# A change to a kernel

A Trainium2 kernel in Tile. Each change is traced through the code before it is run; then its result is given, and at the end why.

## The inputs

The reference program's inputs, by name, type and shape:

~~~text
L0_attn_u: float32 [2, 1024, 128]
L0_attn_W_in: float32 [772, 128]
L0_attn_conv_w: float32 [512, 4]
L0_attn_conv_b: float32 [512]
L0_attn_dt_bias: float32 [4]
L0_attn_A_log: float32 [4]
L0_attn_D: float32 [4]
L0_attn_norm_weight: float32 [256]
L0_attn_W_out: float32 [128, 256]
L0_ffn_w1: float32 [8, 128, 64]
L0_ffn_b1: float32 [8, 64]
L0_ffn_w2: float32 [8, 64, 128]
L0_ffn_b2: float32 [8, 128]
L0_ffn_centroids: float32 [8, 128]
L0_ffn_w_route: float32 [8, 128]
L1_attn_Wq: float32 [128, 128]
L1_attn_Wk: float32 [128, 128]
L1_attn_Wv: float32 [128, 128]
L1_attn_Wb: float32 [128]
L1_attn_ln_g: float32 [128]
L1_attn_ln_b: float32 [128]
L1_ffn_router_w: float32 [8, 128]
L1_ffn_experts_bias: float32 [8]
L1_ffn_w1: float32 [8, 128, 256]
L1_ffn_w3: float32 [8, 128, 256]
L1_ffn_w2: float32 [8, 256, 128]
L1_ffn_sw1: float32 [1, 128, 256]
L1_ffn_sw3: float32 [1, 128, 256]
L1_ffn_sw2: float32 [1, 256, 128]
L2_attn_ln_g: float32 [128]
L2_attn_ln_b: float32 [128]
L2_attn_w_qkv: float32 [128, 384]
L2_attn_b_qkv: float32 [384]
L2_attn_w_gate: float32 [128, 128]
L2_attn_b_gate: float32 [128]
L2_attn_w_proj: float32 [128, 128]
L2_attn_b_proj: float32 [128]
L2_ffn_norm1_w: float32 [128]
L2_ffn_Wq: float32 [128, 128]
L2_ffn_Wk: float32 [128, 32]
L2_ffn_Wv: float32 [128, 32]
L2_ffn_Wo: float32 [128, 128]
L2_ffn_norm2_w: float32 [128]
L2_ffn_router_w: float32 [128, 8]
L2_ffn_router_b: float32 [8]
L2_ffn_W1: float32 [8, 128, 512]
L2_ffn_b1: float32 [8, 512]
L2_ffn_W2: float32 [8, 128, 512]
L2_ffn_b2: float32 [8, 512]
L2_ffn_W3: float32 [8, 512, 128]
L2_ffn_b3: float32 [8, 128]
L3_attn_norm_w: float32 [128]
L3_attn_op_w: float32 [128, 128]
L3_attn_op_b: float32 [128]
L3_attn_f_in_w: float32 [514, 64]
L3_attn_f_conv_w: float32 [384, 4]
L3_attn_f_conv_b: float32 [384]
L3_attn_f_dt_bias: float32 [2]
L3_attn_f_A_log: float32 [2]
L3_attn_f_D: float32 [2]
L3_attn_f_gnorm_w: float32 [128]
L3_attn_f_outp_w: float32 [64, 128]
L3_attn_b_in_w: float32 [514, 64]
L3_attn_b_conv_w: float32 [384, 4]
L3_attn_b_conv_b: float32 [384]
L3_attn_b_dt_bias: float32 [2]
L3_attn_b_A_log: float32 [2]
L3_attn_b_D: float32 [2]
L3_attn_b_gnorm_w: float32 [128]
L3_attn_b_outp_w: float32 [64, 128]
L3_ffn_router_w: float32 [16, 128]
L3_ffn_router_bias: float32 [16]
L3_ffn_up_proj: float32 [16, 128, 64]
L3_ffn_gate_proj: float32 [16, 128, 64]
L3_ffn_down_proj: float32 [16, 64, 128]
L3_ffn_sh_gate: float32 [128, 128]
L3_ffn_sh_up: float32 [128, 128]
L3_ffn_sh_down: float32 [128, 128]
~~~

## The kernel

This version passes the check below. Parts that the changes do not touch are left out, as marked.

~~~python
from contextlib import ExitStack
import numpy as np
import concourse.bacc as bacc
import concourse.bass as bass
import concourse.tile as tile
from concourse import mybir
from concourse.bass_utils import run_bass_kernel_spmd
F32 = mybir.dt.float32
F32R = mybir.dt.float32r
I32 = mybir.dt.int32
AF = mybir.ActivationFunctionType
ALU = mybir.AluOpType
AX = mybir.AxisListType
PSUM = bass.MemoryType.PSUM
DRAM = bass.MemoryType.DRAM
P = 128
NB, SEQ = 2, 1024
T = NB * SEQ
NT = T // P
TPB = SEQ // P
G = 4
NG = NT // G
LATE = [b * NG // NB + n for n in range(NG // NB) for b in range(NB)]
BIG = 1e30
def blocks_of(rows, E):
    return (2 * T + E * (rows - 1)) // rows
MOST = max(r // P * blocks_of(r, E) for r, E in ((P, 8), (2 * P, 8), (P, 16)))
class Pack:
    def __init__(self):
        self.parts, self.at, self.n = [], {}, 0
    def add(self, name, a):
        a = np.asarray(a)
        rows, dims = a.shape[0], a.shape[1:]
        flat = np.zeros((P, int(np.prod(dims))), np.float32)
        flat[:rows] = a.reshape(rows, -1)
        self.at[name] = (rows, self.n, dims)
# ... lines 37 to 40 left out
class View:
    def __init__(self, t, pack):
        self.t, self.at = t, pack.at
    def __getitem__(self, name):
        rows, off, dims = self.at[name]
        n = int(np.prod(dims))
        ap = self.t[:rows, off : off + n]
# ... lines 48 to 126 left out
def pack_l2(i):
# ... lines 128 to 136 left out
    half = P // 2
    theta = f(1.0) / f(10000.0) ** (np.arange(half, dtype=f) / f(half))
    ang = np.arange(SEQ, dtype=f)[:, None] * theta[None, :].astype(f)
    ang = ang.astype(f).reshape(TPB, P, half).transpose(1, 0, 2)
# ... lines 141 to 173 left out
def pack_l3(i):
# ... lines 175 to 182 left out
    for d in "fb":
        k.add(d + "cb", per_channel(i[f"L3_attn_{d}_conv_b"], 3))
        for n in ("dt_bias", "A_log"):
            k.add(d + n, rows_to_all(i[f"L3_attn_{d}_{n}"]))
# ... lines 187 to 211 left out
class Kern:
    def __init__(self, tc, c):
        self.tc, self.nc, self.c = tc, tc.nc, c
        self.turn = 0
    def copy(self, out, in_):
        self.turn += 1
        if self.turn % 2:
            self.nc.scalar.copy(out, in_)
        else:
            self.nc.vector.tensor_copy(out, in_)
    def mm(self, out, lhsT, rhs, start=True, stop=True):
        self.nc.tensor.matmul(out, lhsT=lhsT, rhs=rhs, start=start, stop=stop)
    def to_feature_major(self, ps, src, dst, g):
        pt = ps.tile([P, G, P], F32, name="tp", tag="ps")
        for j in range(G):
            self.nc.tensor.transpose(pt[:, j, :], src(g * G + j), self.c["ident"])
        self.copy(dst[:, g * G * P : (g + 1) * G * P], pt.rearrange("p a b -> p (a b)"))
    def rsqrt(self, out, in_, mul, eps):
        nc = self.nc
# ... lines 231 to 237 stand in the diff
        for j in range(n):
# ... lines 239 to 249 stand in the diff
        for j in range(G):
            i = g * G + j
            self.nc.vector.tensor_scalar(xn[:, i, :], x[:, i, :], mv[:, j, 0:1], rs[:, j : j + 1], ALU.subtract, ALU.mult)
        if xs is not None:
            keep_rows(self, xs, xn, g)
        self.to_feature_major(ps, lambda i: xn[:, i, :], self.xT, g)
        self.mean_squares(self.ms[:, g * G : (g + 1) * G], mv, rs)
    def sumsq(self, pool, out, in_):
        junk = pool.tile([P, in_.free_size()], F32, name="junk", tag="junk", bufs=2)
        self.nc.scalar.activation(junk, in_, AF.Square, accum_out=out)
    def softplus(self, pool, out, x, shape):
        nc = self.nc
        t = lambda n: pool.tile(shape, F32, name="sp" + n, tag="sp" + n)
        e, s, s2, q = t("e"), t("s"), t("s2"), t("q")
        nc.vector.scalar_tensor_tensor(e, x, -1.0, x, ALU.mult, ALU.min)
        nc.scalar.activation(e, e, AF.Exp)
        nc.vector.tensor_scalar_add(s, e, 2.0)
        nc.vector.reciprocal(s, s)
        nc.vector.tensor_mul(s, s, e)
        nc.vector.tensor_mul(s2, s, s)
        nc.vector.tensor_scalar_mul(q, s2, 1.0 / 17.0)
        for k in (15, 13, 11, 9, 7, 5, 3):
            nc.vector.scalar_tensor_tensor(q, q, 1.0 / k, s2, ALU.add, ALU.mult)
        nc.vector.scalar_tensor_tensor(q, q, 1.0, s, ALU.add, ALU.mult)
        nc.vector.tensor_scalar_max(out, x, 0.0)
        nc.vector.scalar_tensor_tensor(out, q, 2.0, out, ALU.mult, ALU.add)
    def top2(self, pool, lg, E):
# ... lines 277 to 280 left out
        for n in range(2):
# ... lines 282 to 289 left out
            if n == 0:
                rest = pool.tile(big, F32, name="rrest", tag="rrest")
                nc.vector.scalar_tensor_tensor(rest, hot, -3e38, cur, ALU.mult, ALU.add)
# ... lines 293 to 304 left out
    def logits(self, pool, ps, xT, w, bias, E):
        pl = ps.tile([P, NT, E], F32, name="plg", tag="ps")
        for i in range(NT):
            self.mm(pl[:, i, :], xT[:, i * P : (i + 1) * P], w)
# ... lines 309 to 311 left out
    def add_scaled(self, acc, i, out, w):
        self.nc.vector.scalar_tensor_tensor(acc[:, i, :], out, w, acc[:, i, :], ALU.mult, ALU.add)
class StateSpace:
    def __init__(self, K, pool, ps, parts):
        self.K, self.pool, self.ps, self.parts = K, pool, ps, parts
        for k, m in enumerate(parts):
            m["state"], m["halo"], m["front"], m["key"] = {}, {}, {}, k
    def steps(self, dt):
        K, pool, ps, parts = self.K, self.pool, self.ps, self.parts
# ... lines 321 to 334 left out
        for k, m in enumerate(parts):
            na = tile(f"na{k}", [P, H])
            nc.scalar.activation(na, m["A_log"], AF.Exp)
            nc.vector.scalar_tensor_tensor(dA[:, k], dt[:, k], -1.0, na.unsqueeze(1).to_broadcast([P, NT, H]), ALU.mult, ALU.mult)
# ... lines 339 to 343 left out
    def stacked(self, units):
        K, ps = self.K, self.ps
        nc = K.nc
        W = G * P
        made = []
        for m, b, n in units:
            nx = m["H"] // 2
            tile = lambda name, shape, bufs=2: self.pool.tile(shape, F32, name="u" + name, tag="u" + name, bufs=bufs)
            xs, sz = tile("xs", [P, nx + 2, W]), tile("sz", [P, nx, W])
# ... lines 353 to 355 left out
            made.append((m, xs, sz, [X[:, b, l0 + near : l0 + near + W], X[:, b, l0 + far : l0 + far + W]]))
            m["front"][b, n] = xs, sz
        for k in range(nx + 2):
            for m, xs, sz, cols in made:
# ... lines 360 to 362 left out
                nc.scalar.activation(xs[:, k, :], px, AF.Silu, bias=m["cb"][:, k : k + 1])
        for k in range(nx):
            banks = []
            for m, xs, sz, cols in made:
# ... lines 367 to 369 left out
            for (m, xs, sz, cols), pz in zip(made, banks):
                nc.scalar.activation(sz[:, k, :], pz, AF.Silu)
    def front(self, units, busy=False):
        nc, K, ps = self.K.nc, self.K, self.ps
        pool = nc.vector if busy else nc.gpsimd
        W = G * P
        tl = lambda a, j: a[:, j * P : (j + 1) * P]
        made = []
        for m, b, n in units:
            nx = m["H"] // 2
            tile = lambda name, shape, bufs=2: self.pool.tile(shape, F32, name="u" + name, tag="u" + name, bufs=bufs)
            xr, xs, sz = tile("xr", [P, nx + 2, W + 3]), tile("xs", [P, nx + 2, W]), tile("sz", [P, nx, W])
# ... lines 382 to 386 left out
            made.append((m, xr, xs, sz, slice(self.start(m, b, n) * P, (self.start(m, b, n) + G) * P)))
            m["front"][b, n] = xs, sz
        for k in range(nx + 2):
            banks = []
            for m, xr, xs, sz, cols in made:
                banks.append(ps.tile([P, W], F32, name="px", tag="ps"))
                K.mm(banks[-1], tl(m["wx"], k), m["xT"][:, cols])
            for (m, xr, xs, sz, cols), px in zip(made, banks):
                base = 0 if m["back"] else 3
                nc.scalar.activation(xs[:, k, :], px, AF.Identity, bias=m["cb"][:, k : k + 1], scale=m["cw"][:, k, 3:4])
                K.copy(xr[:, k, base : base + W], px)
                for t in range(3):
                    at = 3 - t if m["back"] else t
                    nc.vector.scalar_tensor_tensor(xs[:, k, :], xr[:, k, at : at + W], m["cw"][:, k, t : t + 1], xs[:, k, :], ALU.mult, ALU.add)
                nc.scalar.activation(xs[:, k, :], xs[:, k, :], AF.Silu)
        for (m, b, n), (_, xr, _, _, _) in zip(units, made):
# ... lines 403 to 406 left out
        for k in range(nx):
            banks = []
            for m, xr, xs, sz, cols in made:
                banks.append(ps.tile([P, W], F32, name="pz", tag="ps"))
                K.mm(banks[-1], tl(m["wz"], k), m["xT"][:, cols])
            for (m, xr, xs, sz, cols), pz in zip(made, banks):
# ... lines 413 to 416 left out
    def unit(self, m, b, n, busy=False):
        K, ps = self.K, self.ps
# ... lines 419 to 423 left out
        xs, sz = m["front"].pop((b, n))
        four = [P, G, P]
        W = G * P
        tile = lambda name, shape, bufs=2: self.pool.tile(shape, F32, name="u" + name, tag="u" + name, bufs=bufs)
        bank = lambda name, shape=[P, W]: ps.tile(shape, F32, name=name, tag="ps")
# ... lines 429 to 449 left out
        for k in range(nx + 1):
            pt = bank("pt", four)
            for j in range(G):
                nc.tensor.transpose(pt[:, j, :], tl(xs[:, k, :], j), c["ident"])
# ... lines 454 to 459 left out
        for j in range(G):
            K.mm(pcb[:, j, :], tl(xs[:, nx, :], j), tl(xs[:, nx + 1, :], j))
# ... lines 462 to 469 left out
        for a, j in enumerate(order):
# ... lines 471 to 476 left out
            for k in range(nx):
# ... lines 478 to 480 left out
                for h in range(2):
                    half = slice(64 * h, 64 * h + 64)
                    nc.vector.scalar_tensor_tensor(new[:, k, half], state[:, k, half], m["dec"][:, i0 + j, 2 * k + h : 2 * k + h + 1], pst[:, k, half], ALU.mult, ALU.add)
# ... lines 484 to 488 left out
        for k in range(nx):
            py = bank("py")
            for j in range(G):
                for h in range(2):
                    half = slice(64 * h, 64 * h + 64)
                    K.mm(py[half, j * P : (j + 1) * P], xdt[:, k, j, half], E[:, j, 2 * k + h, :])
            nc.vector.scalar_tensor_tensor(y[:, k, :], xs[:, k, :], m["D"][:, k : k + 1], py, ALU.mult, ALU.add)
            live = [(j, st) for j, st in states if st is not None]
            pi = bank("pi")
            for j, st in live:
                K.mm(tl(pi, j), st[:, k, :], tl(xs[:, nx + 1, :], j))
            at = slice(min(j for j, _ in live) * P, (max(j for j, _ in live) + 1) * P)
            t = tile("t", [P, W])
            nc.vector.tensor_mul(t[:, at], pi[:, at], eA[:, k, at])
            pool.tensor_add(y[:, k, at], y[:, k, at], t[:, at])
            pool.tensor_mul(y[:, k, :], y[:, k, :], sz[:, k, :])
            nc.scalar.activation(sq[k], y[:, k, :], AF.Square)
        for j in range(G):
            for k in range(nx):
                K.mm(pss[:, j : j + 1], tl(sq[k], j), c["ones"][:, :1], k == 0, k == nx - 1)
        r = tile("r", [P, G])
        K.rsqrt(r, pss, 1.0 / (P * nx), 1e-5)
        po = bank("pyo", four)
        for j in range(G):
            for k in range(nx):
                K.mm(po[:, j, :], tl(y[:, k, :], j), m["wo"][:, k, :], k == 0, k == nx - 1)
        for j in range(G):
# ... lines 516 to 522 stand in the diff
        pf = es.enter_context(tc.tile_pool(name="f0", bufs=1))
        sa = es.enter_context(tc.tile_pool(name="sa0", bufs=5, space=PSUM))
        sf = es.enter_context(tc.tile_pool(name="sf0", bufs=3, space=PSUM))
        for g in range(NG):
            K.norm(g, sf)
        cs = pf.tile([8, 1], F32, name="cs")
        cn = pf.tile([8, P], F32, name="cn")
        nc.scalar.activation(cn, w["cent"], AF.Square, accum_out=cs)
        nc.scalar.activation(cs, cs, AF.Sqrt)
        nc.vector.tensor_scalar_max(cs, cs, 1e-12)
        nc.vector.reciprocal(cs, cs)
        nc.vector.tensor_scalar_mul(cn, w["cent"], cs)
        pcn = sf.tile([P, 8], F32, name="pcn", tag="ps")
        K.mm(pcn, cn, c["ident"][:8, :8])
        wr = pf.tile([P, 20], F32, name="wr")
        nc.vector.tensor_copy(wr[:, :8], pcn)
        nc.vector.tensor_copy(wr[:, 8:16], w["wr"])
        nc.vector.tensor_copy(wr[:, 16:], w["wdt"])
        pl = sf.tile([P, NT, 20], F32, name="pl", tag="ps")
        for i in range(NT):
            K.mm(pl[:, i, :], xT[:, i * P : (i + 1) * P], wr)
# ... lines 544 to 552 left out
        m = dict(H=4, back=False, xT=xT, wz=w["wz"], wx=w["wx"], cw=w["cw"], cb=w["cb"], dt_bias=w["dt_bias"], A_log=w["A_log"], D=w["D"], wo=wo, out=out)
# ... lines 554 to 558 left out
        nc.vector.tensor_scalar_mul(rn, K.ms, float(P))
# ... lines 560 to 566 left out
        (m1, _), (m2, _) = K.top2(pf, lg, 8)
# ... lines 568 to 585 left out
        nc.vector.scalar_tensor_tensor(b2, high.bitcast(F32), e["blow"], e["b2"], ALU.mult, ALU.add)
# ... lines 587 to 591 left out
        for g in LATE:
            pt = sf.tile([32, G, P], F32, name="pgt", tag="ps")
            for j in range(G):
                K.mm(pt[:, j, :], gates4[:, g * G + j, :], c["ident"])
            gT, high = (pf.tile([32, G, P], F32R, name=n, bufs=2) for n in ("gT", "gTh"))
            nc.scalar.copy(high, pt)
            nc.vector.scalar_tensor_tensor(gT, high.bitcast(F32), e["glow"], pt, ALU.mult, ALU.add)
            hT = pf.tile([P, 4, 512], F32, name="hT", bufs=2)
            for k in range(4):
                ph = sf.tile([P, 512], F32, name="ph", tag="ps")
                K.mm(ph, e["w1"][:, k * P : (k + 1) * P], xT[:, g * 512 : (g + 1) * 512])
                nc.scalar.activation(hT[:, k, :], ph, AF.Gelu, bias=e["b1"][:, k : k + 1])
                pg = sf.tile([P, 512], F32, name="pg", tag="ps")
                K.mm(pg, spread[:, k * P : (k + 1) * P], gT.rearrange("p a b -> p (a b)"))
                nc.vector.tensor_mul(hT[:, k, :], hT[:, k, :], pg)
            po = sf.tile([P, G, P], F32, name="po", tag="ps")
            for j in range(G):
                for k in range(4):
                    K.mm(po[:, j, :], hT[:, k, j * P : (j + 1) * P], e["w2"][:, k, :], k == 0, False)
                K.mm(po[:, j, :], gT[:, j, :], b2, False, True)
            acc = pf.tile([P, G, P], F32, name="acc", bufs=2)
# ... lines 613 to 619 stand in the diff
    with ExitStack() as es:
        pa = es.enter_context(tc.tile_pool(name="a1", bufs=1))
        pg = es.enter_context(tc.tile_pool(name="g1", bufs=1))
        pf = es.enter_context(tc.tile_pool(name="f1", bufs=1))
        sa = es.enter_context(tc.tile_pool(name="sa1", bufs=4, space=PSUM))
        sf = es.enter_context(tc.tile_pool(name="sf1", bufs=4, space=PSUM))
        with tc.tile_pool(name="r1", bufs=1) as pr:
            (m1, h1), (m2, h2) = K.top2(pr, K.logits(pr, sf, xT, w["wr"], w["br"], 8), 8)
            d = Dispatch(K, pf, pr, sf, h1, h2, 8, P, inp["lists"])
            w12 = K.pair_softmax(pf, m1, m2)
        pe = es.enter_context(tc.tile_pool(name="e1", bufs=1))
        loaded = {}
        def load_rows(n0):
            loaded[n0] = pf.tile([P, 2, P], F32, name="xb", bufs=3)
            for n in range(n0, min(n0 + 2, d.n)):
                d.load(loaded[n0][:, n - n0, :], n)
        def block(n0):
            if n0 == 0:
                load_rows(0)
                load_rows(2)
            if n0 + 4 < d.n:
                load_rows(n0 + 4)
            pair = range(n0, min(n0 + 2, d.n))
            m = len(pair)
            xb = loaded.pop(n0)
            tw = []
            for n in pair:
                tw.append(pf.tile([P, 768], F32, name="tw", bufs=4))
                d.weights(tw[-1], n, inp["rows"])
            pt = sf.tile([P, 2, P], F32, name="pxb", tag="ps")[:, :m, :]
            for r in range(m):
                nc.tensor.transpose(pt[:, r, :], xb[:, r, :], c["ident"])
            xbT = pf.tile([P, 2, P], F32, name="xbT", bufs=2)[:, :m, :]
            K.copy(xbT, pt)
            pgt = sf.tile([P, 2, 2, P], F32, name="pgb", tag="ps")[:, :m]
            put = sf.tile([P, 2, 2, P], F32, name="pub", tag="ps")[:, :m]
            for r in range(m):
                for k in range(2):
                    K.mm(pgt[:, r, k, :], tw[r][:, k * P : (k + 1) * P], xbT[:, r, :])
                    K.mm(put[:, r, k, :], tw[r][:, 256 + k * P : 256 + (k + 1) * P], xbT[:, r, :])
            hb = pf.tile([P, 2, 2, P], F32, name="hb", bufs=2)[:, :m]
            sg = pf.tile([P, 2, 2, P], F32, name="sgb", bufs=2)[:, :m]
            nc.scalar.activation(sg, pgt, AF.Silu)
            nc.vector.tensor_mul(hb, sg, put)
            po = sf.tile([P, 2, P], F32, name="pob", tag="ps")[:, :m, :]
            for r in range(m):
                for k in range(2):
                    K.mm(po[:, r, :], hb[:, r, k, :], tw[r][:, 512 + k * P : 512 + (k + 1) * P], k == 0, k == 1)
            yb = pf.tile([P, 2, P], F32, name="yb", bufs=4)[:, :m, :]
            K.copy(yb, po)
            for r, n in enumerate(pair):
                d.store(yb[:, r, :], n)
# ... lines 672 to 674 left out
        nc.sync.dma_start(t13[:, 0, :], inp["sw1"][0])
        nc.sync.dma_start(t13[:, 1, :], inp["sw3"][0])
        nc.sync.dma_start(t2, inp["sw2"][0].rearrange("(k p) m -> p k m", p=P))
        def shared(g):
            rhs = xT[:, g * 512 : (g + 1) * 512]
            hT = pe.tile([P, 2, 512], F32, name="hT")
            for k in range(2):
                pgt = sf.tile([P, 512], F32, name="pgt", tag="ps")
                put = sf.tile([P, 512], F32, name="put", tag="ps")
# ... lines 684 to 688 left out
            po = sf.tile(four, F32, name="po", tag="ps")
# ... lines 690 to 696 left out
        def delta(g):
# ... lines 698 to 702 left out
            for j in range(G):
                i = g * G + j
                pk = sa.tile([P, 257], F32, name="pk", tag="ps")
                K.mm(pk, xT[:, i * P : (i + 1) * P], w["wkvb"])
# ... lines 707 to 720 left out
            K.mm(pq, w["wq"], xT[:, g * 512 : (g + 1) * 512])
            nc.scalar.mul(flat(grp(qT, g)), pq, float(P) ** -0.5)
            kT, kbT = tmp("kT"), tmp("kbT")
            for src, dst in ((kg, kT), (kb, kbT)):
                pt = sa.tile(four, F32, name="pkt", tag="ps")
                for j in range(G):
                    nc.tensor.transpose(pt[:, j, :], src[:, j, :], c["ident"])
# ... lines 728 to 789 left out
                K.mm(po, AT[:, i, :], u, t == 0, True)
                nc.scalar.copy(o[:, i, :], po)
                if t < TPB - 1:
                    psn = sa.tile([P, P], F32, name="pS", tag="ps")
                    K.mm(psn, kn[:, i, :], u)
                    Sn = pg.tile([P, P], F32, name="S", tag="S", bufs=4)
                    if t == 0:
                        nc.vector.tensor_copy(Sn, psn)
                    else:
                        nc.vector.tensor_add(Sn, S[b], psn)
                    S[b] = Sn
        def close(g):
            mv, rs = K.moments(pg, lambda j: o[:, g * G + j, :], G, 1e-5, "lo")
            for j in range(G):
                i = g * G + j
                nc.vector.tensor_scalar(o[:, i, :], o[:, i, :], mv[:, j, 0:1], rs[:, j : j + 1], ALU.subtract, ALU.mult)
            nc.gpsimd.tensor_mul(grp(o, g), grp(o, g), w["g"].unsqueeze(1).to_broadcast(four))
# ... lines 807 to 821 stand in the diff
            scan(t)
        for g in LATE[NB:]:
            close(g)
        for g in range(NG):
            shared(g)
# ... lines 827 to 832 stand in the diff
def layer2(K, x, xn, xT, w, inp):
    nc, tc, c = K.nc, K.tc, K.c
    four = [P, G, P]
    flat = lambda a: a.rearrange("p a b -> p (a b)")
    with ExitStack() as es:
        keep = es.enter_context(tc.tile_pool(name="k2", bufs=1))
        s = keep.tile([P, NT, P], F32, name="s")
        h = keep.tile([P, NT, P], F32, name="h")
        with ExitStack() as e1:
            pf = e1.enter_context(tc.tile_pool(name="f2", bufs=1))
            seqs = [Attention(K, pf, xn, w, h, b) for b in range(NB)]
            ms = K.ms
            with tc.tile_pool(name="sn2", bufs=8, space=PSUM) as sn, tc.tile_pool(name="p2", bufs=1) as pp:
                n1 = w["n1"].rearrange("p (f two) -> p f two", two=2)
                turn = {}
                for n, a in (("cos", 0), ("sin", 0), ("cos", 1), ("sin", 1)):
                    turn[n, a] = pp.tile([P, TPB, 64], F32, name=f"{n}{a}")
                    nc.gpsimd.tensor_mul(turn[n, a], w[n], n1[:, :, a].unsqueeze(1).to_broadcast([P, TPB, 64]))
                for a in seqs:
                    a.prepare(pp, sn, ms, turn)
            pl = e1.enter_context(tc.tile_pool(name="l2", bufs=1))
            for a in seqs:
                a.loop = pl
            with tc.manual_schedule(engines={mybir.EngineType.PE}):
                with ExitStack() as e3:
                    sm = e3.enter_context(tc.tile_pool(name="sm2", bufs=3, space=PSUM))
                    sc = e3.enter_context(tc.tile_pool(name="sc2", bufs=2, space=PSUM))
                    so = e3.enter_context(tc.tile_pool(name="so2", bufs=1, space=PSUM))
                    softmax_attention(K, pf, sm, sc, so, seqs)
        with ExitStack() as e2:
            pa = e2.enter_context(tc.tile_pool(name="a2", bufs=1))
            pf = e2.enter_context(tc.tile_pool(name="m2", bufs=1))
            sa = e2.enter_context(tc.tile_pool(name="sa2", bufs=3, space=PSUM))
            sf = e2.enter_context(tc.tile_pool(name="sf2", bufs=5, space=PSUM))
            hT = pf.tile([P, T], F32, name="hnT")
            rs = pf.tile([P, NT], F32, name="rs")
            hn = pf.tile([P, NT, P], F32, name="hn")
            for g in range(NG):
                for i in range(g * G, g * G + G):
                    K.sumsq(pf, rs[:, i : i + 1], h[:, i, :])
                K.rsqrt(rs[:, g * G : (g + 1) * G], rs[:, g * G : (g + 1) * G], 1.0 / P, 1e-6)
                for i in range(g * G, g * G + G):
                    nc.vector.scalar_tensor_tensor(hn[:, i, :], h[:, i, :], rs[:, i : i + 1], w["n2"], ALU.mult, ALU.mult)
                keep_rows(K, inp["lists"][0], hn, g)
                K.to_feature_major(sf, lambda i: hn[:, i, :], hT, g)
            with tc.tile_pool(name="r2", bufs=1) as pr:
                (m1, h1), (m2, h2) = K.top2(pr, K.logits(pr, sf, hT, w["wr"], w["br"], 8), 8)
# ... lines 880 to 887 stand in the diff
                loaded[n] = pf.tile([P, 2, P], F32, name="xb", bufs=3)
                for r in range(2):
                    d.load(loaded[n][:, r, :], 2 * n + r)
            for n in range(d.n):
                for m in range(0 if n == 0 else n + 2, min(n + 3, d.n)):
                    load_rows(m)
                for _ in range(turns.count(n)):
                    next(linear)
                t = pf.tile([P, inp["rows"].shape[2]], F32, name="tw", bufs=3)
                d.weights(t, n, inp["rows"])
                xb = loaded.pop(n)
                pt = sf.tile([P, 2, P], F32, name="pxb", tag="ps")
                for r in range(2):
                    nc.tensor.transpose(pt[:, r, :], xb[:, r, :], c["ident"])
                xbT = pf.tile([P, 2 * P], F32, name="xbT", bufs=2)
                K.copy(xbT, flat(pt))
                hh = pe.tile([P, 4, 2 * P], F32, name="hh", bufs=2)
                for k0 in (0, 2):
                    p1 = sf.tile([P, 2, 2 * P], F32, name="p1", tag="ps")
                    p2 = sf.tile([P, 2, 2 * P], F32, name="p2", tag="ps")
                    for k in (k0, k0 + 1):
                        K.mm(p1[:, k - k0, :], t[:, k * P : (k + 1) * P], xbT)
                        K.mm(p2[:, k - k0, :], t[:, 512 + k * P : 512 + (k + 1) * P], xbT)
                        sg = pf.tile([P, 2 * P], F32, name="sg", bufs=2)
                        nc.scalar.activation(sg, p1[:, k - k0, :], AF.Silu, bias=t[:, 1536 + k : 1537 + k])
                        nc.vector.scalar_tensor_tensor(hh[:, k, :], p2[:, k - k0, :], t[:, 1540 + k : 1541 + k], sg, ALU.add, ALU.mult)
                po = sf.tile([P, 2, P], F32, name="po", tag="ps")
                for r in range(2):
                    for k in range(4):
                        K.mm(po[:, r, :], hh[:, k, r * P : (r + 1) * P], t[:, 1024 + k * P : 1024 + (k + 1) * P], k == 0, k == 3)
                yb = pf.tile([P, 2, P], F32, name="yb", bufs=3)
# ... lines 919 to 924 stand in the diff
                nc.vector.tensor_mul(grp(h, g), grp(h, g), grp(s, g))
                nc.vector.tensor_add(grp(x, g), grp(x, g), grp(h, g))
                K.norm(g, sf, inp["lists"][0])
class Dispatch:
    def __init__(self, K, keep, pool, ps, h1, h2, E, R, lists):
        self.K, self.n, self.R, self.E = K, blocks_of(R, E), R, E
        self.xs, self.ys = lists
        self.out = []
        nc, tc, c = K.nc, K.tc, K.c
        big = [P, NT, E]
        flat = lambda a: a.rearrange("p a b -> p (a b)")
        tile = lambda n, shape, dt=F32: pool.tile(shape, dt, name="d" + n, tag="d" + n)
        lt, ones, both = tile("lt", [P, P], F32R), tile("on", [P, P], F32R), tile("bo", big, F32R)
        nc.vector.tensor_copy(lt, c["lt"])
        nc.vector.tensor_copy(ones, c["ones"])
        nc.vector.tensor_add(both, h1, h2)
# ... lines 941 to 969 left out
        nc.vector.scalar_tensor_tensor(place, first.unsqueeze(1).to_broadcast(big), float(R), place, ALU.mult, ALU.add)
# ... lines 971 to 975 left out
        whole = tile("wh", [P, 2 * NT], I32)
        nc.vector.tensor_copy(whole, flat(at))
        digits = []
        for n, (op, by) in (("hi", (ALU.logical_shift_right, 7)), ("lo", (ALU.bitwise_and, P - 1))):
            part, as_f = tile(n + "i", [P, 2 * NT], I32), tile(n, [P, 2 * NT])
# ... lines 981 to 983 left out
        rows = self.n * (R // P)
        wide = rows + rows % 2
# ... lines 986 to 997 left out
        self.to, self.of_token = (keep.tile([P, wide], I32, name=n) for n in ("dto", "dfrom"))
        nc.vector.tensor_scalar_add(self.to, pi, float(2 * T))
# ... lines 1000 to 1005 left out
        self.of = keep.tile([P, self.n], I32, name="dof")
        nc.vector.tensor_scalar_min(self.of, ex, float(E - 1))
    def load(self, dst, n):
        self.K.nc.gpsimd.indirect_dma_start(dst, None, self.xs, bass.IndirectOffsetOnAxis(self.of_token[:, n : n + 1], 0))
    def weights(self, dst, n, rows):
        nc = self.K.nc
        e = nc.values_load(self.of[0:1, n : n + 1], engines=[mybir.EngineType.SP], min_val=0, max_val=self.E - 1, skip_runtime_bounds_check_because="a count of experts, at most E - 1")
        nc.sync.dma_start(dst, rows[bass.ds(e, 1)].rearrange("e p m -> p (e m)"))
    def store(self, src, n):
        d = self.K.nc.gpsimd.indirect_dma_start(self.ys, bass.IndirectOffsetOnAxis(self.to[:, n : n + 1], 0), src, None, bounds_check=2 * T - 1, oob_is_err=False)
# ... lines 1016 to 1018 left out
    def fetch(self, pool, acc, g, weights):
        nc, tc = self.K.nc, self.K.tc
        slots = self.ys.rearrange("(k i p) d -> p k i d", k=2, p=P)
        for k, wk in enumerate(weights):
            y = pool.tile([P, G, P], F32, name="yt", tag="yt", bufs=4)
            d = nc.sync.dma_start(y, slots[:, k, g * G : (g + 1) * G, :])
            for q in self.out:
                tc.add_manual_dep(d.ins, q.ins.name, mybir.DependencyInfo(mybir.DependencyClass.Sync, mybir.DependencyReason.DATA), reason="slots of any block")
# ... lines 1027 to 1029 left out
def keep_rows(K, xs, src, g):
    K.nc.sync.dma_start(xs.rearrange("(i p) d -> p i d", p=P)[:, g * G : (g + 1) * G, :], grp(src, g))
def linear_attention(K, pa, sa, xT, ms, w, s):
# ... lines 1033 to 1037 left out
    K.rsqrt(r2, ms, 1.0, 1e-5)
# ... lines 1039 to 1044 left out
    for g in range(NG):
# ... lines 1046 to 1049 left out
        for j in range(G):
            i = g * G + j
            pq = sa.tile([P, 512], F32, name="pqg", tag="ps")
            K.mm(pq, xT[:, i * P : (i + 1) * P], wq)
            nc.vector.tensor_add(qg[:, j, 384:], pq[:, 384:], bq[:, 384:])
            nc.vector.scalar_tensor_tensor(qg[:, j, :384], pq[:, :384], r2[:, i : i + 1], bq[:, :384], ALU.mult, ALU.add)
            nc.scalar.activation(sig[:, j, :], qg[:, j, 384:], AF.Sigmoid, accum_out=gsum[:, j : j + 1])
        kvs.memset(qg[:, :, 384:400], 1.0)
        nc.vector.tensor_scalar(gsum, gsum, 1.0 / P, 1e-5, ALU.mult, ALU.add)
        nc.vector.reciprocal(gsum, gsum)
        qk, e = two("qk", [P, G, 256], 2), two("e", [P, G, 256])
        for j in range(G):
            nc.vector.scalar_tensor_tensor(qk[:, j, :].rearrange("p (a b) -> p a b", b=P), qg[:, j, :256].rearrange("p (a b) -> p a b", b=P), gsum[:, j : j + 1], sig[:, j, :].unsqueeze(1).to_broadcast([P, 2, P]), ALU.mult, ALU.mult)
# ... lines 1063 to 1114 left out
        nc.vector.tensor_add(grp(s, g), pp, w["bp"].unsqueeze(1).to_broadcast(four))
        yield
class Attention:
    def __init__(self, K, pf, xn, w, h, b):
        self.K, self.pf, self.xn, self.w, self.h, self.b = K, pf, xn, w, h, b
        self.mT, self.ao = {}, {}
    def parts(self, pp, dst, src, low):
        high = pp.tile([P, 512], F32R, name="high", tag="high", bufs=2)
        self.K.nc.scalar.copy(high, src)
        self.K.nc.vector.scalar_tensor_tensor(dst, high.bitcast(F32), low, src, ALU.mult, ALU.add)
    def prepare(self, pp, sc, ms, turn):
        K, pf, xn, w, b = self.K, self.pf, self.xn, self.w, self.b
        nc, c = K.nc, K.c
        four = [P, G, P]
        xrT = pp.tile([P, SEQ], F32, name="xrT", bufs=2)
        rs = pp.tile([P, TPB], F32, name="ars", bufs=2)
# ... lines 1131 to 1137 stand in the diff
            pair = xw.rearrange("p t (f two) -> p t f two", two=2)
            xe, xo = pair[:, :, :, 0], pair[:, :, :, 1]
            at = slice(g * G, g * G + G)
            cose, sine, coso, sino = (turn[n, a][:, at, :] for a in range(2) for n in ("cos", "sin"))
            xr = pp.tile(four, F32, name="xr", bufs=2)
            t2 = pp.tile([P, G, 64], F32, name="t2", bufs=2)
            t3 = pp.tile([P, G, 64], F32, name="t3", bufs=2)
            nc.gpsimd.tensor_mul(xr[:, :, :64], xe, cose)
            nc.gpsimd.tensor_mul(t2, xo, sino)
            nc.gpsimd.tensor_sub(xr[:, :, :64], xr[:, :, :64], t2)
            nc.gpsimd.tensor_mul(xr[:, :, 64:], xe, sine)
            nc.gpsimd.tensor_mul(t3, xo, coso)
            nc.gpsimd.tensor_add(xr[:, :, 64:], xr[:, :, 64:], t3)
            K.to_feature_major(sc, lambda i: xr[:, i % G, :], xrT, g)
        self.qT = qT = pf.tile([P, 4, SEQ], F32R, name="qT", bufs=2)
        self.kT = kT = pf.tile([P, SEQ], F32R, name="kT", bufs=2)
# ... lines 1154 to 1177 left out
    def maxima(self, sb, shared, sm):
        K, pf, qT, kT = self.K, self.pf, self.qT, self.kT
# ... lines 1180 to 1184 left out
        starts = sorted({a for a, *_ in banks})
        mx = pf.tile([P, len(starts), 4, 4], F32, name=f"mx{len(starts)}", bufs=3)
        def bank(a, m, j, k, g, masked):
# ... lines 1188 to 1191 left out
            def scores():
                if not masked:
                    tile.append(sm.tile([P, 512], F32, name="pm", tag="pm"))
                rows = slice(32 * g, 32 * g + 32)
                for jj in range(k):
                    K.mm(tile[0][:, jj * m : (jj + 1) * m], qT[rows, j + jj, now], kT[rows, a : a + m], not masked, jj == k - 1 or not masked)
# ... lines 1198 to 1200 left out
        def largest():
# ... lines 1202 to 1209 left out
            nc.vector.scalar_tensor_tensor(m[:, :, :, 1], top, -1.0, m[:, :, :, 0].bitcast(F32), ALU.mult, ALU.subtract)
# ... lines 1211 to 1217 left out
    def weights(self, sb, tb, shared, sc):
        K, qT, kT = self.K, self.qT, self.kT
        scale = float(np.float32(1.0) / np.sqrt(np.float32(8.0)))
        now = slice(sb * P, (sb + 1) * P)
        pair = [P, 2, 4, P]
        psc = [sc.tile(pair, F32, name="psc", tag="ps") for _ in range(2)]
        bank = lambda g: psc[g // 2][:, g % 2]
        rows = lambda g: slice(32 * g, 32 * g + 32)
# ... lines 1226 to 1229 left out
        for g in range(4):
            K.mm(bank(g), kT[rows(g), tb * P : (tb + 1) * P], qT[rows(g), :, now], tb < sb, False)
        for g in range(4):
            K.mm(bank(g), shared["ones"][rows(g), :], self.mT[sb][rows(g), :, :], False, True)
        self.pr = []
        for ps in psc:
            pr = self.loop.tile(pair, F32, name="pr", bufs=4)
# ... lines 1237 to 1246 left out
    def close(self, sb, sm):
        K, pf, w = self.K, self.pf, self.w
# ... lines 1249 to 1264 left out
        def third():
            ph = sm.tile([P, P], F32, name="pho", tag="pm")
            K.mm(ph, aT, w["wo"])
            nc.vector.tensor_add(self.h[:, i, :], ph, self.xn[:, i, :])
        return first, second, third
def softmax_attention(K, pf, sm, sc, so, seqs):
# ... lines 1271 to 1280 left out
    tiles = [(b, sb) for b in range(NB) for sb in range(TPB)]
    steps = [(b, sb, tb) for b, sb in tiles for tb in range(sb + 1)]
    first = [steps.index((b, sb, 0)) for b, sb in tiles]
    plan = []
    for n, (b, sb) in enumerate(tiles):
# ... lines 1286 to 1288 left out
    def take(kind, s, most):
# ... lines 1290 to 1295 left out
        while len(out) < min(want, most):
            p = next(p for p in plan if p[kind])
# ... lines 1298 to 1310 left out
    def whole(units):
        for full, _ in units:
            if full:
                full()
    def rows(units):
        live = [r() for _, r in units]
        while live:
            live = [r for r in live if next(r, r) is not r]
# ... lines 1319 to 1326 left out
    def phase(units):
        for a in range(0, len(units), 3):
            whole(units[a : a + 3])
            rows(units[a : a + 3])
# ... lines 1331 to 1336 left out
    for s, (b, sb, tb) in enumerate(steps):
        A = seqs[b]
        before = take("masked", s, 3)
        after = take("plain", s, 6)
# ... lines 1341 to 1343 left out
        after = after[:3]
# ... lines 1345 to 1348 left out
        next(w)
        rows(before)
        next(w, None)
        rows(after[:3])
        rows(after[3:])
# ... lines 1354 to 1364 left out
class Weights3:
    def __init__(self, K, pool, ps, w, w3):
        nc = K.nc
        self.x = []
        for dr in "fb":
            wst = w3[dr + "cw"]
            nc.gpsimd.tensor_mul(wst, wst, w3[dr + "wx"].unsqueeze(1).to_broadcast([P, 2, 384]))
            nc.vector.tensor_scalar_mul(wst, wst, w3[dr + "n"])
            self.x.append(wst)
        self.z = pool.tile([P, P], F32, name="wzn")
        nc.vector.tensor_scalar_mul(self.z, w["wz"], w["nw"])
        self.r = pool.tile([P, 20], F32, name="wrn")
        nc.vector.tensor_copy(self.r[:, :16], w["wr"])
        nc.vector.tensor_scalar_mul(self.r[:, 16:], w["wdt"], w["nw"])
        self.o = []
        for n, dr in enumerate("fb"):
            rows = slice(64 * n, 64 * n + 64)
            pw = ps.tile([P, P], F32, name="pwo", tag="ps")
            K.mm(pw, w["outp"][rows, :], w["opT"][rows, :])
            self.o.append(pool.tile([P, 1, P], F32, name=dr + "wo"))
            nc.vector.tensor_scalar_mul(self.o[n][:, 0, :], pw, w[dr + "nw"])
def layer3(K, x, xn, xT, w, inp, out):
    nc, tc, c = K.nc, K.tc, K.c
    four = [P, G, P]
    with ExitStack() as es:
        pa = es.enter_context(tc.tile_pool(name="a3", bufs=1))
        pf = es.enter_context(tc.tile_pool(name="f3", bufs=1))
        sa = es.enter_context(tc.tile_pool(name="sa3", bufs=4, space=PSUM))
        sf = es.enter_context(tc.tile_pool(name="sf3", bufs=4, space=PSUM))
        made = inp["made"]()
        X = [pa.tile([P, NB, SEQ + 2], F32, name=f"X{d}") for d in "fb"]
        nc.gpsimd.memset(X[0][:, :, :3], 0.0)
        nc.gpsimd.memset(X[1][:, :, SEQ - 1 :], 0.0)
        rs = pa.tile([P, NT], F32, name="ars")
        pl = sf.tile([P, NT, 20], F32, name="plg", tag="ps")
        t3 = tc.tile_pool(name="t3", bufs=1)
# ... lines 1401 to 1407 stand in the diff
                nc.scalar.activation(xw[:, j, :P], xn[:, i, :], AF.Copy, scale=rs[:, i : i + 1])
            nc.gpsimd.tensor_copy(xw[:, :, P:], xw[:, :, :64])
            b, l0 = g * G // TPB, g * G % TPB * P
            for swap in range(2):
                pt = sa.tile(four, F32, name="tpx", tag="ps")
                for j in range(G):
                    nc.tensor.transpose(pt[:, j, :], xw[:, j, 64 * swap : 64 * swap + P], c["ident"])
                pt = pt.rearrange("p a b -> p (a b)")
                up, down = pt[:64], pt[64:]
                if swap:
                    m = min(512, SEQ - 1 - l0)
                    K.copy(X[0][64:, b, l0 + 3 : l0 + 3 + m], down[:, :m])
                    m = 0 if l0 else 1
                    K.copy(X[1][:64, b, l0 + m - 1 : l0 + 511], up[:, m:])
                else:
                    K.copy(X[0][:64, b, l0 + 2 : l0 + 514], up)
                    K.copy(X[1][64:, b, l0 : l0 + 512], down)
            for i in range(g * G, g * G + G):
                K.mm(pl[:, i, :], xT[:, i * P : (i + 1) * P], made.r)
        t3.__exit__(None, None, None)
        with tc.tile_pool(name="r3", bufs=1) as pr:
# ... lines 1429 to 1431 left out
            nc.vector.tensor_mul(pdt, pl[:, :, 16:], rs.unsqueeze(2).to_broadcast([P, NT, 4]))
            (m1, h1), (m2, h2) = K.top2(pr, lg, 16)
            d = Dispatch(K, pf, pr, sf, h1, h2, 16, P, inp["lists"])
            w12 = K.pair_softmax(pf, m1, m2)
        pe = es.enter_context(tc.tile_pool(name="e3", bufs=1))
        s0 = pa.tile([P, NT, P], F32, name="s")
        for g in range(NG):
            nc.gpsimd.tensor_add(grp(s0, g), grp(xn, g), w["opb"].unsqueeze(1).to_broadcast(four))
        def gated(i, po, r):
            nc.vector.scalar_tensor_tensor(s0[:, i, :], po, r, s0[:, i, :], ALU.mult, ALU.add)
        parts = []
        for n, dr in enumerate("fb"):
            parts.append(dict(H=2, back=n == 1, X=X[n], wz=made.z, wx=made.x[n], cb=w[dr + "cb"], dt_bias=w[dr + "dt_bias"], A_log=w[dr + "A_log"], D=w[dr + "D"], wo=made.o[n], out=gated))
# ... lines 1445 to 1451 left out
        def load_rows(n0):
            loaded[n0] = pf.tile(four, F32, name="xb", bufs=2)
            for n in range(n0, min(n0 + 4, d.n)):
                d.load(loaded[n0][:, n - n0, :], n)
        load_rows(0)
        for n0 in range(0, d.n, 4):
            part = range(n0, min(n0 + 4, d.n))
            m = len(part)
            if n0 + 4 < d.n:
                load_rows(n0 + 4)
            xb = loaded.pop(n0)
            tw = pf.tile([P, 4, 256], F32, name="tw", bufs=3)
            for n in part:
                d.weights(tw[:, n - n0, :], n, inp["rows"])
            pt = sf.tile(four, F32, name="pxb", tag="ps")[:, :m, :]
# ... lines 1467 to 1470 left out
            pg = sf.tile(four, F32, name="pgb", tag="ps")[:, :m, :]
# ... lines 1472 to 1477 left out
            pt = sf.tile([64, 4, P], F32, name="phb", tag="ps")[:, :m, :]
# ... lines 1479 to 1482 left out
            po = sf.tile(four, F32, name="pob", tag="ps")[:, :m, :]
# ... lines 1484 to 1490 left out
        for g in range(NG):
            rhs = xT[:, g * 512 : (g + 1) * 512]
            pgt = sf.tile([P, 512], F32, name="pgt", tag="ps")
            put = sf.tile([P, 512], F32, name="put", tag="ps")
# ... lines 1495 to 1500 left out
            po = sf.tile(four, F32, name="psh", tag="ps")
# ... lines 1502 to 1514 left out
def build(tc, io, packs):
    nc = tc.nc
    with ExitStack() as ctx:
        pool = ctx.enter_context(tc.tile_pool(name="const", bufs=1))
        x = pool.tile([P, NT, P], F32, name="x")
        src = io["x"].rearrange("b (t p) d -> p (b t) d", p=P)
        for g in range(NG):
            nc.sync.dma_start(grp(x, g), src[:, g * G : (g + 1) * G, :])
        xn = pool.tile([P, NT, P], F32, name="xn")
        xT = pool.tile([P, T], F32, name="xT")
        def load(into, n, by=nc.scalar):
            t = into.tile([P, packs[n].n], F32, name="w_" + n)
            by.dma_start(t, io[n])
            return View(t, packs[n])
        K = Kern(tc, load(pool, "c"))
        K.x, K.xn, K.xT, K.small = x, xn, xT, pool
        K.ms = pool.tile([P, NT], F32, name="ms")
        dram = ctx.enter_context(tc.tile_pool(name="lists", bufs=1, space=DRAM))
        lists = {n: dram.tile([rows, P], F32, name=n) for n, rows in (("xs", T), ("ys", 2 * T))}
        views = {}
# ... lines 1535 to 1552 stand in the diff
    packs = {"c": const_pack(), "l0": pack_l0(i), "e0": pack_e0(i), "l1": pack_l1(i), "l2": pack_l2(i), "l3": pack_l3(i), "x3": pack_x3(i)}
    arrays = {n: k.array() for n, k in packs.items()}
    arrays.update(rows1=rows_l1(i), rows2=rows_l2(i), rows3=rows_l3(i))
    arrays["x"] = np.ascontiguousarray(i["L0_attn_u"])
    for n in ("sw1", "sw3", "sw2"):
        arrays[n] = np.ascontiguousarray(i["L1_ffn_" + n])
    nc = bacc.Bacc("TRN2", target_bir_lowering=False, num_devices=1)
    io = {n: nc.dram_tensor(f"in_{n}", a.shape, F32, kind="ExternalInput").ap() for n, a in arrays.items()}
    io["out"] = nc.dram_tensor("out", (NB, SEQ, P), F32, kind="ExternalOutput").ap()
    with tile.TileContext(nc) as tc:
        build(tc, io, packs)
    r = run_bass_kernel_spmd(nc, [{f"in_{n}": a for n, a in arrays.items()}], core_ids=[0])
    return r.results[0]["out"]
~~~

## The check

Each version is built for the chip and then run in the instruction-level simulator with its race detector on. The run must end, and the outputs must be finite and agree with the reference within bounds. A version can fail by a data race, a semaphore race, a deadlock, NaN or inf, wrong values, a read of memory that it has not written, or a refusal by the build. The simulator fills memory that was never written with NaN and refuses most reads of bytes that still belong to an earlier tile. Tile gives a tile its slot at its first write; tiles of one tag take their slots in the order in which the code first writes them, while other ready work may be reordered; a deadlock over slots is found when the kernel is built.

## Change 1, to the kernel above

~~~diff
--- before.py
+++ after.py
@@ -231,7 +231,23 @@
         nc.vector.tensor_scalar(out, in_, mul, eps, ALU.mult, ALU.add)
         nc.scalar.activation(out, out, AF.Sqrt)
         nc.vector.reciprocal(out, out)
-    def moments(self, pool, src, n, eps, tag):
+    def rsqrt_pool(self, out, in_, eps):
+        p = self.nc.gpsimd
+        n = in_.free_size()
+        tile = lambda name, dt=F32: self.small.tile([P, n], dt, name=name, tag=f"{name}{n}", bufs=2)
+        v, h, t, y = tile("rqv"), tile("rqh"), tile("rqt"), tile("rqy", I32)
+        p.tensor_scalar_add(v, in_, eps)
+        p.tensor_copy(h, v.bitcast(I32))
+        p.tensor_scalar(h, h, -0.5, float(0x5F3759DF), ALU.mult, ALU.add)
+        p.tensor_copy(y, h)
+        y = y.bitcast(F32)
+        for _ in range(3):
+            p.tensor_mul(t, y, y)
+            p.tensor_mul(t, t, v)
+            p.tensor_scalar(t, t, -0.5, 1.5, ALU.mult, ALU.add)
+            p.tensor_mul(out, y, t)
+            y = out
+    def moments(self, pool, src, n, eps, tag, quiet=False):
         nc = self.nc
         mv = pool.tile([P, n, 2], F32, name=tag + "mv", tag=tag + "mv", bufs=2)
         rs = pool.tile([P, n], F32, name=tag + "rs", tag=tag + "rs", bufs=2)
@@ -239,11 +255,14 @@
             st = pool.tile([P, 6], F32, name=tag + "st", tag=tag + "st", bufs=4)
             nc.vector.bn_stats(st, src(j))
             nc.vector.bn_aggr(mv[:, j, :], st)
-        self.rsqrt(rs, mv[:, :, 1], 1.0, eps)
+        if quiet:
+            self.rsqrt_pool(rs, mv[:, :, 1], eps)
+        else:
+            self.rsqrt(rs, mv[:, :, 1], 1.0, eps)
         return mv, rs
     def mean_squares(self, out, mv, rs):
-        self.nc.vector.tensor_mul(out, mv[:, :, 1], rs)
-        self.nc.vector.tensor_mul(out, out, rs)
+        self.nc.gpsimd.tensor_mul(out, mv[:, :, 1], rs)
+        self.nc.gpsimd.tensor_mul(out, out, rs)
     def norm(self, g, ps, xs=None):
         x, xn = self.x, self.xn
         mv, rs = self.moments(self.small, lambda j: x[:, g * G + j, :], G, 1e-5, "ln")
@@ -516,7 +535,7 @@
             m["out"](i0 + j, po[:, j, :], r[:, j : j + 1])
 def grp(a, g):
     return a[:, g * G : (g + 1) * G, :]
-def layer0(K, x, xn, xT, w, e, xs):
+def layer0(K, x, xn, xT, w, e):
     nc, tc, c = K.nc, K.tc, K.c
     with ExitStack() as es:
         pa = es.enter_context(tc.tile_pool(name="a0", bufs=1))
@@ -613,7 +632,6 @@
             nc.scalar.activation(acc, po, AF.Silu)
             nc.vector.tensor_mul(grp(s, g), grp(s, g), acc)
             nc.vector.tensor_add(grp(x, g), grp(x, g), grp(s, g))
-            K.norm(g, sf, xs)
 def layer1(K, x, xn, xT, w, inp):
     nc, tc, c = K.nc, K.tc, K.c
     four = [P, G, P]
@@ -807,15 +825,12 @@
             nc.gpsimd.tensor_add(grp(o, g), grp(o, g), w["b"].unsqueeze(1).to_broadcast(four))
         for g in LATE[:NB]:
             delta(g)
-        half = 20
-        for n0 in range(0, half, 2):
+        for n0 in range(0, d.n, 2):
             block(n0)
         for t in range(G):
             scan(t)
         for g in LATE[NB:]:
             delta(g)
-        for n0 in range(half, d.n, 2):
-            block(n0)
         for g in LATE[:NB]:
             close(g)
         for t in range(G, TPB):
@@ -827,6 +842,7 @@
         for g in LATE:
             d.fetch(pe, acc, g, w12)
             nc.scalar.activation(grp(acc, g), grp(acc, g), AF.Silu)
+        for g in LATE:
             nc.vector.tensor_mul(grp(acc, g), grp(acc, g), grp(o, g))
             nc.vector.tensor_add(grp(x, g), grp(x, g), grp(acc, g))
             K.norm(g, sf)
@@ -880,8 +896,8 @@
                 d = Dispatch(K, pf, pr, sf, h1, h2, 8, 2 * P, inp["lists"])
                 w12 = K.pair_softmax(pf, m1, m2)
             pe = e2.enter_context(tc.tile_pool(name="e2", bufs=1))
+            inp["load"]()
             linear = linear_attention(K, pa, sa, xT, ms, w, s)
-            inp["next"](sf)
             turns = [0, 0, d.n // 2, d.n - 1]
             loaded = {}
             def load_rows(n):
@@ -919,6 +935,7 @@
                 nc.vector.tensor_add(yb, po, t[:, 1544:].unsqueeze(1).to_broadcast([P, 2, P]))
                 for r in range(2):
                     d.store(yb[:, r, :], 2 * n + r)
+            inp["next"](sf)
             for g in range(NG):
                 d.fetch(pe, h, g, w12)
                 nc.scalar.activation(grp(h, g), grp(h, g), AF.Silu)
@@ -1131,7 +1148,7 @@
         for g in range(TPB // G):
             tiles = range(b * TPB + g * G, b * TPB + g * G + G)
             gr = rs[:, g * G : (g + 1) * G]
-            K.rsqrt(gr, ms[:, tiles.start : tiles.stop], 1.0, 1e-6)
+            K.rsqrt_pool(gr, ms[:, tiles.start : tiles.stop], 1e-6)
             xw = pp.tile(four, F32, name="xw", bufs=2)
             for j, i in enumerate(tiles):
                 nc.scalar.activation(xw[:, j, :], xn[:, i, :], AF.Copy, scale=gr[:, j : j + 1])
@@ -1401,7 +1418,7 @@
         tmp = t3.__enter__()
         for g in range(NG):
             gr = rs[:, g * G : (g + 1) * G]
-            K.rsqrt(gr, K.ms[:, g * G : (g + 1) * G], 1.0, 1e-5)
+            K.rsqrt_pool(gr, K.ms[:, g * G : (g + 1) * G], 1e-5)
             xw = tmp.tile([P, G, 192], F32, name="xw", bufs=2)
             for j in range(G):
                 i = g * G + j
@@ -1535,18 +1552,20 @@
         with tc.tile_pool(name="const0", bufs=1) as pool0:
             w0 = load(pool0, "l0")
             e0 = load(pool0, "e0")
-            layer0(K, x, xn, xT, w0, e0, lists["xs"])
+            layer0(K, x, xn, xT, w0, e0)
         later = ctx.enter_context(tc.tile_pool(name="const3", bufs=1))
         views["l3"] = load(later, "l3")
         pair = lists["xs"], lists["ys"]
         made = {}
-        def ahead(ps):
-            p3 = ctx.enter_context(tc.tile_pool(name="x3", bufs=1, side="right"))
-            made[3] = Weights3(K, p3, ps, views["l3"], load(p3, "x3", nc.sync))
+        def load3():
+            made["pool"] = ctx.enter_context(tc.tile_pool(name="x3", bufs=1, side="right"))
+            made["x3"] = load(made["pool"], "x3", nc.sync)
+        def make3(ps):
+            made[3] = Weights3(K, made["pool"], ps, views["l3"], made["x3"])
         with tc.tile_pool(name="const2", bufs=1) as pool0:
             views.update((n, load(pool0, n)) for n in ("l1", "l2"))
             layer1(K, x, xn, xT, views["l1"], {"rows": io["rows1"], "lists": pair, **{n: io[n] for n in ("sw1", "sw3", "sw2")}})
-            layer2(K, x, xn, xT, views["l2"], {"rows": io["rows2"], "lists": pair, "next": ahead})
+            layer2(K, x, xn, xT, views["l2"], {"rows": io["rows2"], "lists": pair, "load": load3, "next": make3})
         layer3(K, x, xn, xT, views["l3"], {"made": lambda: made[3], "rows": io["rows3"], "lists": pair}, io["out"].rearrange("b (t p) d -> p (b t) d", p=P))
 def kernel(**inputs):
     i = {n: np.asarray(a) for n, a in inputs.items()}
~~~

### Trace

1. The hunks in the diff's order.
 - a) New `rsqrt_pool` on `nc.gpsimd`: four tags `rqv`/`rqh`/`rqt`/`rqy` plus n, bufs=2, in pool `small`, with `rqy` int32. `moments` gains `quiet=False`.
 - b) `moments` branches on `quiet`. `mean_squares` moves from VectorE to GpSimd (`mv`, `rs`, `K.ms`).
 - c) `layer0` loses its parameter `xs`.
 - d) The last line of layer 0's `for g in LATE` loop, `K.norm(g, sf, xs)`, is removed (buffers `xn`, `xT`, `K.ms`, DRAM tile `lists["xs"]`, one PSUM slot of `sf`).
 - e) In layer 1 the two `block` loops become one, placed before the first scans.
 - f) Layer 1's tail loop is split in two after the Silu.
 - g) In layer 2 `inp["load"]()` is new and `inp["next"](sf)` moves behind the block loop.
 - h) `Attention.prepare` and layer 3 call `rsqrt_pool` on `K.ms` slices.
 - i) `build` splits `ahead` into `load3` and `make3` and drops `lists["xs"]` from the `layer0` call.

2. `rsqrt_pool`: are its operands legal and written first? With a slice of four columns, `in_.free_size()` is 4, so the tags are `rqv4` and so on, each [P, 4]. The writes are `v`, then `h` from `v.bitcast(I32)`, then `h` in place, then `y` from `h`, then `t` from `y`. Everything is in SBUF: `K.ms` and `mv` are SBUF tiles, and `rs`/`gr` are SBUF slices, so the Trainium skill's rule that GpSimd cannot touch PSUM is not met. The dependencies between consecutive Pool instructions are Tile's to synchronise, and each lane reads its own partition anyway.

3. Arithmetic of `rsqrt_pool`. `h` holds the bit pattern of v as a number, rounded to 24 bits, so the error is at most 64 units in about 1e9. `h*-0.5 + 0x5F3759DF` gives the usual seed, and the copy to int32 writes its pattern. For v = 1.0 (0x3F800000 = 1065353216) the result is 1597463007 - 532676608 = 1064786399, about 0.966 as a float. Trip one gives t = 1.5 - 0.5*0.933 = 1.0334, so out is about 0.9983. Trip two reads `y = out`, giving about 0.999996. Trip three reaches fp32 accuracy. In trips two and three `tensor_mul(out, y, t)` is elementwise in place on the same address, and `t` is recomputed from `y` before it. Both eps values are positive, and the normalised mean squares are non-negative. It closes.

4. Slots of those tags. Each call first-writes v, h, y, t once each, and with two slots per tag the third call waits for the first call's last reader. Those readers are inside the same call, so no cycle arises. Growth is a few small tiles; no sum is needed.

5. `mean_squares` on GpSimd: `mv[:, :, 1]` and `rs` are SBUF, `out` is a `K.ms` slice. The second multiply reads `out` after the first; Tile tracks both. No use of `quiet=True` is printed, so `norm` keeps the old `rsqrt` unless an unprinted call sets it. Legal.

6. Removed norm, first consequence. Who writes `lists["xs"]` before layer 1 reads it? The only printed writer is `keep_rows(K, xs, src, g)`, which does `K.nc.sync.dma_start(xs.rearrange(...)[:, g * G : (g + 1) * G, :], ...)`. Its printed callers are `norm`, guarded by `if xs is not None: keep_rows(self, xs, xn, g)`, and layer 2's `keep_rows(K, inp["lists"][0], hn, g)`.

7. The calls of `norm` after the change, in program order:
 - layer 0's opening `for g in range(NG): K.norm(g, sf)`, with xs None;
 - layer 1's tail `K.norm(g, sf)`, with xs None;
 - layer 2's tail `K.norm(g, sf, inp["lists"][0])`, which does pass xs.
 Before the change, layer 0's LATE loop passed xs for g in 0, 2, 1, 3 and thus wrote all 2048 rows. After it, nothing printed writes xs until layer 2.

8. Could a replacement norm sit in layer 1's opening? The hunk offsets answer that: after (d) the shift is +18 (old 619, new 637), and the next hunk starts at old 807, new 825, again +18. Nothing is inserted in between. The opening of `layer1` is printed as far as `block`: pools, then `K.top2(pr, K.logits(pr, sf, xT, ...))`, then `Dispatch(..., inp["lists"])`. No norm stands there.

9. The reader: `Dispatch.__init__` sets `self.xs, self.ys = lists`, and `load` does `indirect_dma_start(dst, None, self.xs, IndirectOffsetOnAxis(self.of_token[:, n : n + 1], 0))`. Layer 1's `block(0)` calls `load_rows(0)` and `load_rows(2)`, so d.load(0) is the first gather. With R = 128 and E = 8, `blocks_of` gives (4096 + 8*127)//128 = 39 blocks, and every one gathers rows of xs.
 Those bytes belong to a DRAM tile created in `build` by `dram.tile([rows, P], F32, name=n)`, with no printed write yet. Its first write now lies in layer 2's `hn` loop, after these reads in program order. So the gather reads memory never written. Some of Dispatch's body is left out; the printed part only stores the handle, and those lines are unchanged.

10. Second consequence of the same removal. `xT`, `xn` and `K.ms` still hold the values from layer 0's opening norms, taken before `nc.vector.tensor_add(grp(x, g), grp(x, g), grp(s, g))`. Layer 1's router, `delta` and `shared` would read the normalised input of layer 0 instead of its output. Those bytes are written, so this part is a finite wrong value, independent of step 9.

11. Layer 1 reordering. The single loop runs n0 = 0, 2, ..., 38; the last pair has one block (`min(n0 + 2, 39)`), as before. `load_rows(n0 + 4)` runs while n0 + 4 < 39, so the last is load_rows(38) at n0 = 34. `xb` has bufs=3, and at any trip n0, n0+2 and n0+4 are live: three slots, enough. `delta(LATE[:NB])` still precedes `scan(0..3)`, `delta(LATE[NB:])` precedes the later scans, and `close` follows the scans of its groups. No order is broken.

12. The split tail loop. The first loop fetches and applies Silu to all four groups of `acc`; the second multiplies by `o` and norms. `yt` is a rotating tag with bufs=4 consumed inside `fetch`. Distinct columns of `acc` hold each group's result. Closed.

13. Layer 2. `load3` opens the right-side pool and loads `x3`, and `make3` reads `made["pool"]` and `made["x3"]` later. `inp["load"]()` precedes `inp["next"](sf)`, and `made[3]` is set before layer 3's `inp["made"]()`. `Weights3` takes PSUM from `sf`, still open at that point, with tag `ps`. The view `l3` is loaded before layer 1. Closed.

14. Layer 3 and `prepare`: `gr` receives every column through `out` before the `AF.Copy` activation uses `scale=`. `K.ms` is written by layer 1's and layer 2's tail norms respectively. Closed.

15. Weighing. The decisive point is step 9: the gather of `lists["xs"]` in layer 1 precedes any printed write of it, in program order, on every schedule. It is met before the stale `xT` of step 10 can show in an output. If the check let those bytes through they would be NaN, but the first thing met is the read of an unwritten tile. The forecast is a failure as a read of memory never written.

Verdict before the run: it reads memory that it has not written, or goes out of bounds (chance of passing: 2 in 100).

### Result

The version produced NaN or inf.

~~~text
NonfiniteError: xs_70 has 16384 nan elements, 100% of the runs that the gather moves
~~~

## Trying a fix

Steps 6 to 9 found this: `xs_70` is the list `lists["xs"]`, and 16384 NaN elements are one gather of 128 rows by 128 channels, 100% unwritten. Restoring layer 0's `K.norm(g, sf, xs)` also cures step 10's stale `xT`, `xn` and `K.ms`.

~~~diff
--- before.py
+++ after.py
@@ -536,5 +536,5 @@
 def grp(a, g):
     return a[:, g * G : (g + 1) * G, :]
-def layer0(K, x, xn, xT, w, e):
+def layer0(K, x, xn, xT, w, e, xs):
     nc, tc, c = K.nc, K.tc, K.c
     with ExitStack() as es:
@@ -633,4 +633,5 @@
             nc.vector.tensor_mul(grp(s, g), grp(s, g), acc)
             nc.vector.tensor_add(grp(x, g), grp(x, g), grp(s, g))
+            K.norm(g, sf, xs)
 def layer1(K, x, xn, xT, w, inp):
     nc, tc, c = K.nc, K.tc, K.c
@@ -1553,5 +1554,5 @@
             w0 = load(pool0, "l0")
             e0 = load(pool0, "e0")
-            layer0(K, x, xn, xT, w0, e0)
+            layer0(K, x, xn, xT, w0, e0, lists["xs"])
         later = ctx.enter_context(tc.tile_pool(name="const3", bufs=1))
         views["l3"] = load(later, "l3")
~~~

The four norms in `LATE` cover groups 0 to 3, so all 2048 rows of the list, and `xT`, `xn` and `K.ms`, are renewed from layer 0's output before layer 1 reads them. The norm takes the PSUM slot it held before the change. Open risks are the accuracy and integer conversion of `rsqrt_pool` and the reordered layer 1. Chance of passing: 87 in 100.

The patched version passed the check.

The run confirms that restoring the norm cures the fault, though the patched version was not run on a chip. The patch gives up the removal of layer 0's norm and of the parameter `xs`; the rest of the change stays. A second `for g in LATE` loop at the end of layer 0, like the one in layer 1's tail, would be another place for the norm (not run). No run tested `rsqrt_pool` or the reordered blocks alone.

## Why change 1 failed

Every row that a gather can fetch has to be stored first, and the stated NaN fill makes a missing store visible where the row was never written before; the order of stores and gathers comes from the code. Before the change, the `keep_rows` call inside layer 0's norm stored all four groups ahead of layer 1's `Dispatch`. By the code a chip would be harmed too: the experts would compute on whatever bytes that DRAM held (not run).

The trace in hindsight. The cause was reached; the kind of failure was misnamed. Steps 6 to 9 decided it.

Step 15 is false in "the first thing met is the read of an unwritten tile": the check reported a NonfiniteError, because the gather moved the NaN fill. Step 3's "t = 1.5 - 0.5*0.933 = 1.0334" is off: the seed squared is 0.9336, so t is 1.0332; 0.9983 stands.

Step 10's stale `xT` is a real second fault by the code, cured by the same restored norm and never shown by a run of its own. Step 12's "consumed inside `fetch`" rested on left-out lines. The result settles step 9's reservation about the left-out lines of `Dispatch`: none of them had filled the rows that the gather moved. Step 14's "respectively" pairs the norms the wrong way round: layer 1's tail norms write the `K.ms` that `prepare` reads, and layer 2's write what layer 3 reads.

To carry over. When a change deletes a call that also stores to a DRAM list, search for every other writer of that list and check that the writers left store every row that a gather can fetch, with the values that it needs, before that gather. Check too that the other buffers the call refreshed are still refreshed.
